# A change to a kernel

A Trainium2 kernel in raw Bass. Each change is traced through the code before it is run; then its result is given, and at the end why.

## The inputs

From the reference program:

~~~python
kernel_name = 'mk_gnn_preln_d1_gnn_r16_8da1f6'
~~~

The reference program's inputs, by name, type and shape:

~~~text
x: float32 [6250, 64]
src: int32 [206250]
dst: int32 [206250]
edge_attr_64: float32 [206250, 64]
L0_gnn_enc_node_w: float32 [64, 64]
L0_gnn_enc_node_b: float32 [64]
L0_gnn_enc_edge_w: float32 [64, 64]
L0_gnn_enc_edge_b: float32 [64]
L0_gnn_ln_g: float32 [4, 64]
L0_gnn_ln_b: float32 [4, 64]
L0_gnn_mlp1_w: float32 [4, 64, 128]
L0_gnn_mlp1_b: float32 [4, 128]
L0_gnn_mlp_ln_g: float32 [4, 128]
L0_gnn_mlp_ln_b: float32 [4, 128]
L0_gnn_mlp2_w: float32 [4, 128, 64]
L0_gnn_mlp2_b: float32 [4, 64]
L0_gnn_t: float32 [4]
~~~

## The kernel

This version passes the check below. Parts that the changes do not touch are left out, as marked.

~~~python
import concourse.bass as bass
from concourse import mybir
from contextlib import ExitStack
N_NODES = 6250
N_EDGES = 206250
C = 64
BANK = 512
C2 = 2 * C
LAYERS = 4
P = 128
STREAMS = 4
LANES = 32
N = 256
W = 2 * N
BLOCKS = N // LANES
CHUNKS = 202
PAIRS = CHUNKS // 2
N2 = 2 * N
W2 = 2 * W
QUADS = CHUNKS // 4
SLOT_PAIRS = (QUADS + 1, QUADS)
assert CHUNKS % 4 == 2
QUARTER = CHUNKS * N
# ... lines 24 to 30 stand in the diff
GROUPS = TILES // GROUP
assert GROUPS * GROUP == TILES
WIDTHS = (4, 7, 7, 7, 7, 7, 6, 4)
NODE_GROUPS = len(WIDTHS)
FIRST = tuple(sum(WIDTHS[:i]) for i in range(NODE_GROUPS))
assert sum(WIDTHS) == TILES and max(WIDTHS) <= GROUP
FIND = 512
FIND_BLOCKS = EDGE_ROWS // FIND
SEEK = TILES + 2
assert FIND_BLOCKS * FIND == EDGE_ROWS
PIECES = 6
TARGETS = 3
EMPTY_ROW = EDGE_ROWS
# ... lines 44 to 49 stand in the diff
def build_program(nc, x, src, dst, dst_blocks, few, ids, attr, enc_w, edge_w, w1, w2, rows, columns, final_row, consts, out):
    f32, bf16, i32 = mybir.dt.float32, mybir.dt.bfloat16, mybir.dt.int32
    ALU = mybir.AluOpType
    ACT = mybir.ActivationFunctionType
    AXIS = mybir.AxisListType
    ds = bass.ds
# ... lines 56 to 80 stand in the diff
        w1_s = sb("w1_s", [C + 1, C2])
        w2_s = sb("w2_s", [C2, C + 2])
        rows_s = sb("rows_s", [P, 3 * C])
# ... lines 84 to 95 left out
        dst_i = sb("dst_i", [P, COLS + 1], i32)
        resets_s = sb("resets_s", [P, COLS], bf16)
        few_i = sb("few_i", [P, FIND_BLOCKS - 1 + PIECES], i32)
# ... lines 99 to 101 left out
        ids_i = sb("ids_i", [P, 3], i32)
        ids_f = sb("ids_f", [P, 3])
        seek = sb("seek", [P, SEEK])
        found = sb("found", [P, 2, SEEK])
        block_i = sb("block_i", [P, SEEK], i32)
        find_tmp = sb("find_tmp", [P, 10, SEEK])
# ... lines 108 to 126 stand in the diff
        arena = sb("arena", [P, TILES * C2])
        ends = arena[:, :].rearrange("p (t w) -> p t w", t=TILES)
        found_rows = [arena[:, 2048 + FIND * i:2048 + FIND * i + FIND].bitcast(i32) for i in range(GROUP)]
        x_s = sb("x_s", [P, TILES * C])
        h = sb("h", [P, TILES * C])
        tab = sb("tab", [P, TILES * C])
# ... lines 133 to 150 left out
        head_parts = sb("head_parts", [HEADS, 4])
        head_m = sb("head_m", [HEADS, 2])
# ... lines 153 to 158 left out
        psum = ctx.enter_context(nc.psum_tensor("psum", [P, 8 * BANK], f32))
        logit = [psum[:, BANK * s:BANK * s + W] for s in range(2)]
        weight = [psum[:, BANK * (2 + s):BANK * (2 + s) + W] for s in range(2)]
        wmsg = psum[:, 4 * BANK:4 * BANK + W]
# ... lines 163 to 165 left out
        heads_ps = psum[0:TARGETS, 4 * BANK + 6 * P:4 * BANK + 6 * P + 2 * HEADS]
# ... lines 167 to 193 left out
        reset_in = [sem(f"reset_in{s}") for s in range(2)]
        product_done = sem("product_done")
        product_copied = sem("product_copied")
        product_out = [sem(f"product_out{u}") for u in range(2)]
        turn_done = sem("turn_done")
        summed = sem("summed")
        message_done = sem("message_done")
        logit_done = sem("logit_done")
        scanned = sem("scanned")
        diff_done = sem("diff_done")
        relu_done = sem("relu_done")
        exps_done = sem("exps_done")
        weighted = sem("weighted")
# ... lines 207 to 214 stand in the diff
        counted = sem("counted")
        shifted = sem("shifted")
        end_steps = sem("end_steps")
# ... lines 218 to 224 stand in the diff
        head_done = sem("head_done")
        tail_ps = sem("tail_ps")
        merge_steps = sem("merge_steps")
# ... lines 228 to 256 left out
        pool_passed = sem("pool_passed")
# ... lines 258 to 261 left out
        def wait(eng, s, count):
            if not (isinstance(count, int) and count <= 0):
                eng.wait_ge(s, count)
        def hold(eng, passed, s, count):
            if not (isinstance(count, int) and count <= 0):
                eng.wait_ge(s, count)
                eng.sem_inc(passed, 1)
        def chunk_quads(eng, layer, body, tail=2):
# ... lines 270 to 276 left out
        def pair_quads(eng, layer, body, tail):
            for u in range(2):
                body(layer * CHUNKS + 2 * u, u, 0, u)
            with eng.Fori(1, (PAIRS - tail) // 2) as j:
                for u in range(2):
                    body(layer * CHUNKS + 4 * j + 2 * u, 2 * j + u, j, u)
            for m in range(PAIRS - tail, PAIRS):
# ... lines 284 to 288 left out
        def halves(columns):
            return columns.rearrange("p (q w) -> p q w", q=2)
        def pairs_before(layer, j, u):
            return SLOT_PAIRS[u] * layer + j
        def table_stores(layer):
            return 16 * (GROUPS + NODE_GROUPS * layer)
        def all_layers(eng, body):
            body(0)
            with eng.Fori(1, LAYERS) as layer:
# ... lines 298 to 301 left out
        def _(sp):
            def load_params(layer):
                sp.dma_start(w1_s[:, :], w1[layer]).then_inc(params_in, 16)
                sp.dma_start(w2_s[:, :], w2[layer]).then_inc(params_in, 16)
                sp.dma_start(rows_s[:, :], rows[layer]).then_inc(params_in, 16)
# ... lines 307 to 320 stand in the diff
            sp.dma_start(few_i[:, :], few.to_broadcast([P, FIND_BLOCKS - 1 + PIECES])).then_inc(seek_in, 16)
            sp.dma_start(ids_i[:, :], ids).then_inc(seek_in, 16)
            sp.dma_start(cst[:, :], consts).then_inc(const_in, 16)
            sp.dma_start(x_s[:, :], x).then_inc(x_in, 16)
            sp.dma_start(encw_s[:, :], enc_w).then_inc(const_in, 16)
            sp.dma_start(dst_i[:, :], dst).then_inc(dst_in, 16)
            sp.dma_start(columns_s[:, :], columns).then_inc(const_in, 16)
            sp.dma_start(final_s[:, :], final_row).then_inc(const_in, 16)
# ... lines 329 to 351 stand in the diff
                    sp.wait_ge(rows_ready, n + 2)
                    sp.dma_start(state_v[m], rows_out[u][:, :]).then_inc(rows_stored[u], 16)
                def pair(n, m, j, u):
# ... lines 355 to 373 stand in the diff
                        store_rows(n, m, u)
                pair_quads(sp, layer, pair, tail=LEAD + 2 if isinstance(layer, int) else 3)
                sp.wait_ge(merged_ready, layer + 1)
# ... lines 377 to 381 left out
            layer_body(0)
            with sp.Fori(1, LAYERS) as layer:
                load_params(layer)
# ... lines 385 to 391 stand in the diff
            sp.dma_start(out, arena[:, 0:TILES * C]).then_inc(out_stored, 16)
            sp.wait_ge(out_stored, 16)
# ... lines 394 to 401 stand in the diff
        @block.gpsimd
        def _(pool):
            for t in range(SEEK):
                hold(pool, pool_passed, block_found, t // GROUP + 1)
                hold(pool, pool_passed, counted, t - GROUP + 1)
                pool.indirect_dma_start(
                    found_rows[t % GROUP], None, dst_blocks,
                    bass.IndirectOffsetOnAxis(ap=block_i[:, t:t + 1], axis=0)).then_inc(block_in[t % GROUP], 16)
            def layer_body(layer):
                hold(pool, pool_passed, table_out, table_stores(layer))
                def chunk(n, k, j, i, last):
# ... lines 413 to 419 stand in the diff
                        pool.indirect_dma_start(
                            gathered[u][:, at:at + C], None, table,
# ... lines 422 to 436 stand in the diff
                    pool.indirect_dma_start(
                        head_rows[:, C2 * i:C2 * i + C2], None, state[0:EDGE_ROWS, :],
                        bass.IndirectOffsetOnAxis(ap=head_row_i[0:TARGETS, i:i + 1], axis=0)).then_inc(heads_in, 16)
                hold(pool, pool_passed, empty_out, 16)
                if isinstance(layer, int):
                    pool.wait_ge(end_ready, 1)
                hold(pool, pool_passed, merged_stored, 16 * (layer + 1))
                for i in range(NODE_GROUPS):
                    for tile in range(FIRST[i], FIRST[i] + WIDTHS[i]):
                        pool.indirect_dma_start(
                            ends[:, tile, :], None, state,
                            bass.IndirectOffsetOnAxis(ap=end_i[:, tile:tile + 1], axis=0)).then_inc(ends_part[i], 16)
            all_layers(pool, layer_body)
        @block.tensor
        def _(pe):
            def products(n, j, u, st):
                if st == 0:
                    pe.wait_ge(attr_in[u], 16 * (j + 1))
                wait(pe, product_copied, n)
                for q in range(2):
                    for half in range(2):
                        at, col = N2 * half + N * st, P * (2 * q + half)
                        last = pe.matmul(made_ps[:, N * q:N * q + N], edgew_s[:, col:col + P], attr_s[u][:, at:at + N],
# ... lines 460 to 464 left out
            with pe.Fori(0, GROUPS) as g:
                hold(pe, pe_passed, enc["pre"], g + 1)
# ... lines 467 to 477 left out
            for i in range(2):
                pe.matmul(small_ps[:, TILES * i:TILES * i + TILES], down, found[:, i, 0:TILES], start=True, stop=False,
                          skip_group_check=True)
                last = pe.matmul(small_ps[:, TILES * i + 1:TILES * i + TILES], wrap, found[:, i, 0:TILES - 1], start=False,
# ... lines 482 to 484 left out
            def layer_body(layer):
                pe.wait_ge(mix_ready, layer + 1)
                hold(pe, pe_passed, params_in, 48 * (layer + 1))
                pe.matmul(small_ps[0:C + 1, 0:C2], mix[:, :], w1_s[:, :], start=True, stop=True).then_inc(mixed, 1)
                if isinstance(layer, int):
# ... lines 490 to 514 left out
                def hidden(i):
                    n = layer * NODE_GROUPS + i
                    pe.wait_ge(preT_copied, n + 1)
                    wait(pe, norm_ready, n)
# ... lines 519 to 529 left out
                def conv(i):
                    n = layer * NODE_GROUPS + i
                    pe.wait_ge(normT_ready, n + 1)
                    wait(pe, h_added, n)
# ... lines 534 to 547 left out
        def _(act):
            def copy_products(u, st):
                act.activation(made_s[u][:, W * st:W * st + W], made_ps, ACT.Copy).then_inc(product_copied, 1)
# ... lines 551 to 563 left out
            def encode_tail(g, last):
# ... lines 565 to 567 left out
                act.activation(preT[0:C, :], preT_ps[0:C, :], ACT.Copy).then_inc(enc["Tcopy"], 1)
# ... lines 569 to 571 left out
                act.activation(tab[:, ds(g * GROUP * C, GROUP * C)], conv_ps, ACT.Copy).then_inc(enc["z"], 1)
# ... lines 573 to 578 left out
            for u in range(2):
                act.activation(idx_s[u][:, :], idx_all[:, 2 * BLOCKS * u:2 * BLOCKS * u + 2 * BLOCKS], ACT.Copy).then_inc(idx_ready, 1)
            for n in range(4, 6):
                act.wait_ge(product_done, n + 1)
                act.wait_ge(product_out[0], 16)
                copy_products(0, n % 2)
            def layer_body(layer):
                def copy_idx(m, u):
                    act.activation(idx_s[u][:, :], idx_all[:, ds(m * 2 * BLOCKS, 2 * BLOCKS)], ACT.Copy).then_inc(idx_ready, 1)
# ... lines 588 to 610 stand in the diff
                    act.activation(decay[s][:, :], decay[s][:, :], ACT.Exp, scale=-1.0)
                    act.activation(weight[s], weight[s], ACT.Exp, scale=-1.0).then_inc(exps_done, 1)
                    if s == 1:
                        following = 2 * j + u + 2
                        copy_idx(u if isinstance(j, int) and following >= PAIRS else following, u)
                    if isinstance(layer, int) and (not isinstance(k, int) or k + 2 * LEAD < CHUNKS):
                        if s == 0:
                            act.wait_ge(product_out[1 - u], 16 * (j + 1 + u))
                        act.wait_ge(product_done, n + 2 * LEAD + 1)
# ... lines 620 to 624 left out
                def copy_pre(i):
                    n = layer * NODE_GROUPS + i
                    act.wait_ge(preT_done, n + 1)
                    wait(act, hid_done, n)
                    act.activation(preT[0:C, 0:WIDTHS[i] * P], preT_ps[0:C, 0:WIDTHS[i] * P], ACT.Copy).then_inc(preT_copied, 1)
# ... lines 630 to 639 left out
                def scale_hidden(i):
                    n = layer * NODE_GROUPS + i
                    act.wait_ge(rstd1_done, n + 1)
                    wait(act, normT_done, n)
                    for j in range(WIDTHS[i]):
                        last = act.activation(norm[:, C2 * j:C2 * j + C2], hid_ps[:, C2 * j:C2 * j + C2], ACT.Copy,
                                              scale=rstd1[:, j:j + 1])
                    last.then_inc(norm_ready, 1)
                def relu_norm(i):
                    n = layer * NODE_GROUPS + i
                    act.wait_ge(normT_done, n + 1)
                    wait(act, conv_done, n)
# ... lines 652 to 670 left out
        def _(v):
            v.memset(eps_ln[:, :], EPS_LN)
            v.memset(preT[C:C + 1, :], 1.0)
            v.memset(empty[:, 0:C], 1.0)
            v.memset(empty[:, C:C2], -EPS_MSG)
            v.memset(h[:, :], 0.0)
            v.memset(run[1][:, :], 0.0).then_inc(made, 1)
            v.wait_ge(seek_in, 32)
            v.tensor_copy(few_f[:, :], few_i[:, :])
            v.tensor_copy(ids_f[:, :], ids_i[:, :]).then_inc(seek_steps, 1)
            v.wait_ge(const_in, 80)
            v.tensor_copy(seek[:, 0:TILES], node_ids)
            v.wait_ge(seek_steps, 1)
            v.tensor_tensor(seek[:, TILES:SEEK], ids_f[:, 0:2], seek_off, ALU.add).then_inc(seek_steps, 1)
# ... lines 685 to 687 left out
            v.tensor_tensor(piece_bias[:, 4:6], piece_bias[:, 4:6], head_tmp[:, 0, :], ALU.mult).then_inc(seek_steps, 1)
            v.wait_ge(seek_steps, 5)
            v.tensor_scalar(piece_bias[:, :], piece_bias[:, :], BIG, -BIG, ALU.mult, ALU.add).then_inc(seek_steps, 1)
# ... lines 691 to 699 left out
            def count_in_blocks(group):
                for t in group:
                    v.wait_ge(block_in[t % GROUP], 16 * (t // GROUP + 1))
                    wait(v, counted, t - 1)
# ... lines 704 to 707 left out
            def mark_resets():
# ... lines 709 to 714 left out
                v.tensor_scalar(resets_s[:, :], apart, -BIG, None, ALU.mult).then_inc(resets_made, 1)
# ... lines 716 to 719 left out
            for g in range(GROUPS):
                for i in range(GROUP):
                    at = (g * GROUP + i) * C
                    last = v.bn_stats(stats[:, 6 * i:6 * i + 6], x_s[:, at:at + C])
# ... lines 724 to 730 left out
                wait(v, enc["pre"], g)
                v.reciprocal(rstd[:, :], dev[:, :]).then_inc(enc["rstd"], 1)
                v.wait_ge(enc["rstd"], g + 1)
                v.scalar_tensor_tensor(shift[:, :], means(moments), -1.0, rstd[:, :], ALU.mult,
                                       ALU.mult).then_inc(enc["shift"], 1)
# ... lines 736 to 738 left out
            v.tensor_tensor(x_s[:, :].rearrange("p (t c) -> p t c", c=C), x_s[:, :].rearrange("p (t c) -> p t c", c=C),
                            final_s[:, :].unsqueeze(1).to_broadcast([P, TILES, C]), ALU.add)
            q1, q2, q3 = (float(QUARTER * i) for i in range(1, 4))
# ... lines 742 to 746 left out
            upto, first, last_in, first_in, odd, even_at, odd_at, row, part, has = (find_tmp[:, i, 0:TILES] for i in range(10))
            v.scalar_tensor_tensor(upto_all, found[:, 0, :], float(FIND), found[:, 1, :], ALU.mult, ALU.add).then_inc(end_steps, 1)
            v.wait_ge(end_steps, 1)
            at, sign, off, low, lane = (head_tmp[:, i, :] for i in range(5))
            v.tensor_scalar(at, upto_all[:, TILES:SEEK], q1, q3, ALU.max, ALU.min).then_inc(end_steps, 1)
            v.wait_ge(end_steps, 2)
            v.tensor_tensor(at, at, head_sign, ALU.mult).then_inc(end_steps, 1)
            v.wait_ge(end_steps, 3)
            v.tensor_tensor(at, at, head_off, ALU.add).then_inc(end_steps, 1)
            v.wait_ge(end_steps, 4)
            at_i, pair_i, low_i, lane_i, block_at = (head_place[:, i, :] for i in range(5))
            v.tensor_copy(at_i, at).then_inc(end_steps, 1)
            v.wait_ge(end_steps, 5)
            v.tensor_scalar(pair_i, at_i, 9, None, ALU.logical_shift_right)
            v.tensor_scalar(low_i, at_i, N2 - 1, None, ALU.bitwise_and)
            v.tensor_scalar(lane_i, at_i, LANES - 1, None, ALU.bitwise_and)
            v.tensor_scalar(block_at, at_i, 5, 2 * BLOCKS - 1, ALU.logical_shift_right, ALU.bitwise_and).then_inc(end_steps, 1)
            v.wait_ge(end_steps, 6)
            v.tensor_copy(at, pair_i)
            v.tensor_copy(low, low_i)
# ... lines 767 to 779 stand in the diff
            v.wait_ge(shifted, 1)
            v.tensor_copy(has, small_ps[:, TILES:2 * TILES]).then_inc(end_steps, 1)
            v.wait_ge(end_steps, 11)
            v.scalar_tensor_tensor(first, small_ps[:, 0:TILES], float(FIND), has, ALU.mult, ALU.add)
# ... lines 784 to 787 left out
            v.tensor_scalar(first_in, first, q1, None, ALU.is_ge)
            v.tensor_tensor(has, upto, first, ALU.is_gt).then_inc(end_steps, 1)
# ... lines 790 to 792 left out
            v.scalar_tensor_tensor(first_in, first, q2, first_in, ALU.is_ge, ALU.add).then_inc(end_steps, 1)
            v.wait_ge(end_steps, 14)
            v.scalar_tensor_tensor(first_in, first, q3, first_in, ALU.is_ge, ALU.add)
            v.scalar_tensor_tensor(even_at, last_in, -float(QUARTER), upto, ALU.mult, ALU.add)
            v.scalar_tensor_tensor(odd_at, last_in, float(QUARTER), first, ALU.mult, ALU.subtract).then_inc(end_steps, 1)
# ... lines 798 to 800 left out
            v.scalar_tensor_tensor(odd_at, odd_at, float(QUARTER), odd, ALU.add, ALU.mult).then_inc(end_steps, 1)
# ... lines 802 to 804 left out
            at_i, pair_i, lane_i, block_at = (place[:, i, 0:TILES] for i in range(4))
# ... lines 806 to 808 left out
            v.tensor_scalar(lane_i, at_i, LANES - 1, None, ALU.bitwise_and)
# ... lines 810 to 815 left out
            v.scalar_tensor_tensor(row, odd, float(STREAMS * N2 // N2), last_in, ALU.mult, ALU.add)
            v.scalar_tensor_tensor(even_at, odd_at, float(2 * BLOCKS), even_at, ALU.mult, ALU.add)
            v.tensor_tensor(part, first_in, last_in, ALU.is_ge).then_inc(end_steps, 1)
            v.wait_ge(end_steps, 22)
            v.scalar_tensor_tensor(row, row, float(N2), even_at, ALU.mult, ALU.add)
            v.tensor_tensor(odd, first_in, last_in, ALU.is_lt).then_inc(end_steps, 1)
            v.wait_ge(end_steps, 23)
            v.tensor_tensor(row, row, part, ALU.mult)
            v.scalar_tensor_tensor(odd, first_in, float(MERGED_ROW), odd, ALU.add, ALU.mult).then_inc(end_steps, 1)
            v.wait_ge(end_steps, 24)
            v.tensor_tensor(row, row, odd, ALU.add).then_inc(end_steps, 1)
            v.wait_ge(end_steps, 25)
            v.scalar_tensor_tensor(row, row, -float(EMPTY_ROW), has, ALU.add, ALU.mult).then_inc(end_steps, 1)
# ... lines 829 to 836 stand in the diff
                v.tensor_tensor(bias_col[:, :], columns_s[:, ds(layer * 6, 2)], columns_s[:, ds(layer * 6 + 2, 2)],
                                ALU.add).then_inc(columns_ready, 1)
                hold(v, dve_passed, columns_ready, layer + 1)
                v.tensor_scalar(mix[0:C, C:C + 1], columns_s[0:C, ds(layer * 6 + 5, 1)], EPS_MSG, None, ALU.add).then_inc(mix_ready, 1)
                hold(v, dve_passed, params_in, 48 * (layer + 1))
                v.tensor_scalar(neg_beta[:, :], beta_row, -1.0, None, ALU.mult)
                v.tensor_scalar(mean_junk[:, 0:C], w2_s[:, 0:C], -1.0 / C, 0.0, ALU.mult, ALU.add, accum_out=neg_means[:, 0:1])
                v.tensor_scalar(mean_junk[:, C:C2], b2_row, -1.0 / C, 0.0, ALU.mult, ALU.add,
                                accum_out=neg_means[:, 1:2]).then_inc(prepare_steps, 1)
                hold(v, dve_passed, prepare_steps, steps + 1)
                v.tensor_scalar(w2c_s[:, :], w2_s[:, 0:C], neg_means[:, 0:1], None, ALU.add)
                v.tensor_scalar(b2c_row[:, :], b2_row, neg_means[:, 1:2], None, ALU.add)
                hold(v, dve_passed, mixed, layer + 1)
                v.tensor_scalar(mean_junk[0:C + 1, :], small_ps[0:C + 1, 0:C2], -1.0 / C2, 0.0, ALU.mult, ALU.add,
                                accum_out=neg_means[0:C + 1, 2:3]).then_inc(prepare_steps, 1)
# ... lines 852 to 862 stand in the diff
                    s, u, st = i % 2, i // 2, i % 2
                    if st == 0:
                        v.wait_ge(edges_in[u], 16 * (pairs_before(layer, j, u) + 1))
                    v.wait_ge(turn_done, n + 1)
                    v.tensor_tensor(turned[s], turned[s], edges[u][:, W * st:W * st + W], ALU.add).then_inc(summed, 1)
# ... lines 868 to 899 stand in the diff
                                             run[1 - s][:, N * q + N - 1:N * q + N], ALU.mult, ALU.add)
                    v.wait_ge(weighted, n + 1)
                    for q in range(2):
                        last = v.tensor_tensor_scan(run[s][:, W + N * q:W + N * q + N], decay[s][:, N * q:N * q + N],
                                                    wmsg[:, N * q:N * q + N], run[1 - s][:, W + N * q + N - 1:W + N * q + N],
                                                    ALU.mult, ALU.add)
                    last.then_inc(accumulated, 1)
                def turn_sums(n, j, i):
                    s, u, st = i % 2, i // 2, i % 2
                    v.wait_ge(accumulated, n + 1)
                    if st == 0:
                        wait(v, rows_stored[u], 16 * pairs_before(layer, j, u))
                    v.transpose(rows_out[u][:, 2 * W * st:2 * W * st + 2 * W].rearrange("p (b x c) -> p x b c", x=4, c=LANES),
                                run[s][:, :]).then_inc(rows_ready, 1)
                def chunk(n, k, j, i, last):
                    early = isinstance(k, int) and k < 2
# ... lines 916 to 920 left out
                        add_products(*following)
                    differences(n, i, last)
# ... lines 923 to 932 stand in the diff
                chunk_quads(v, layer, chunk)
                sums_end = run[1][:, :].rearrange("p (x w) -> p x w", w=N)[:, :, N - 1]
                v.tensor_copy(tails[:, 2:6], sums_end).then_inc(tail_ready, 1)
                hv = h[:, :].rearrange("p (t c) -> p t c", c=C)
                v.tensor_tensor(hv, hv, b2c_row[:, :].unsqueeze(1).to_broadcast([P, TILES, C]), ALU.add).then_inc(b2_added, 1)
                hold(v, dve_passed, heads_in, 96 * (layer + 1))
                v.scalar_tensor_tensor(head_m[:, :], head_parts[:, 0:2], t_col[0:HEADS, :], head_parts[:, 2:4], ALU.mult,
                                       ALU.max).then_inc(head_done, 1)
                v.wait_ge(tail_ps, layer + 1)
                def by_piece(columns):
                    return columns.rearrange("p (q g c) -> p g q c", q=2, c=LANES)
                def split(columns):
                    return columns.rearrange("p (g q c) -> p g q c", q=2, c=LANES)
                full = 4 * C
                v.tensor_tensor(split(merge_arg[:, 0:full]), by_piece(tails_ps[:, 0:2 * P]),
                                piece_bias[0:TARGETS, 0:4].unsqueeze(2).unsqueeze(3).to_broadcast([TARGETS, 4, 2, LANES]), ALU.add)
                v.tensor_tensor(split(merge_arg[:, full:6 * C]), by_piece(heads_ps),
                                piece_bias[0:TARGETS, 4:6].unsqueeze(2).unsqueeze(3).to_broadcast([TARGETS, 2, 2, LANES]),
# ... lines 951 to 955 left out
                v.tensor_tensor(pieces, pieces, merge_max[:, :].unsqueeze(1).to_broadcast([TARGETS, PIECES, C]),
                                ALU.subtract).then_inc(merge_args, 1)
                v.wait_ge(merge_exps, layer + 1)
                for i in range(2):
                    v.tensor_tensor(split(merge_sum[:, PIECES * C * i:PIECES * C * i + full]),
                                    by_piece(tails_ps[:, 2 * P * (i + 1):2 * P * (i + 2)]), split(merge_arg[:, 0:full]), ALU.mult)
                last = v.tensor_tensor(merge_sum[:, :].rearrange("p (x k c) -> p x k c", x=2, c=C)[:, :, 4:6, :],
                                       head_rows[:, :].rearrange("p (k x c) -> p x k c", x=2, c=C),
                                       pieces[:, 4:6, :].unsqueeze(1).to_broadcast([TARGETS, 2, 2, C]), ALU.mult)
# ... lines 965 to 969 left out
                hold(v, dve_passed, gamma_ready, layer + 1)
                hold(v, dve_passed, b2_added, layer + 1)
                def aggregate(i):
                    n, w = layer * NODE_GROUPS + i, WIDTHS[i]
                    hold(v, dve_passed, ends_part[i], 16 * w * (layer + 1))
# ... lines 975 to 978 left out
                    v.tensor_tensor(q, rows[:, :, C:C2], q, ALU.mult).then_inc(quot_steps, 1)
                    v.wait_ge(quot_steps, 2 * n + 2)
                    wait(v, preT_done, n - 1)
                    v.tensor_tensor(pre[i % 2][:, 0:w * C], quot_ps[:, 0:w * C], tab[:, tiles(i, C)], ALU.add).then_inc(pre_ready, 1)
                def invert_hidden(i):
                    n, w = layer * NODE_GROUPS + i, WIDTHS[i]
                    hold(v, dve_passed, dev1_ready, n + 1)
                    v.reciprocal(rstd1[:, 0:w], dev1[:, 0:w]).then_inc(rstd1_done, 1)
                def add_conv(i):
# ... lines 988 to 991 left out
                    for j in range(w):
                        at = C * (FIRST[i] + j)
# ... lines 994 to 999 left out
                def next_table(i):
# ... lines 1001 to 1004 left out
                    for j in range(w):
                        at = C * (FIRST[i] + j)
# ... lines 1007 to 1010 left out
                    v.tensor_tensor(tab[:, tiles(i, C)].rearrange("p (t c) -> p t c", c=C),
                                    quot_ps[:, 0:w * C].rearrange("p (t c) -> p t c", c=C),
                                    neg_beta[:, :].unsqueeze(1).to_broadcast([P, w, C]), ALU.max).then_inc(tab_ready, 1)
# ... lines 1014 to 1023 left out
            v.wait_ge(tab_ready, NODE_GROUPS * LAYERS)
            v.tensor_tensor(arena[:, 0:TILES * C], tab[:, :], x_s[:, :], ALU.add).then_inc(out_ready, 1)
def kernel(**inputs):
    import numpy as np
# ... lines 1028 to 1030 left out
    def arr(name):
        return np.asarray(inputs[name])
    pad_nodes, pad_edges = TILES * P - N_NODES, EDGE_ROWS - N_EDGES
    x = np.concatenate([arr("x"), np.zeros((pad_nodes, C), np.float32)])
    src = np.concatenate([arr("src"), np.zeros(pad_edges, np.int32)])
    dst = np.concatenate([arr("dst"), np.full(pad_edges, N_NODES, np.int32)])
    attr = np.concatenate([arr("edge_attr_64"), np.zeros((pad_edges, C), np.float32)])
    streams = lambda a: np.stack([q if i % 2 == 0 else q[::-1] for i, q in enumerate(np.split(a, STREAMS))])
    at = [QUARTER * i for i in range(STREAMS)]
    pieces = dst[[at[1] - 1, at[1], at[3] - 1, at[3], at[2] - 1, at[2]]]
    few = np.concatenate([dst[FIND - 1:-FIND:FIND], pieces])[None]
    ids = np.zeros((P, 3), np.int32)
    ids[:, 0:2] = dst[at[2]]
    ids[:LANES, 0] = dst[at[2] - 1]
    ids[:TARGETS, 2] = dst[[at[1] - 1, at[2], at[3]]]
    dst_blocks = dst.reshape(FIND_BLOCKS, FIND)
    src, dst, attr = streams(src), streams(dst), streams(attr)
    stream_end = np.full((STREAMS, 1), -1, np.int32)
    windows = np.lib.stride_tricks.sliding_window_view(np.concatenate([dst, stream_end], axis=1), COLS + 1, axis=1)
    g = {k[len("L0_gnn_"):]: arr(k) for k in inputs if k.startswith("L0_gnn_")}
    wide = lambda a: np.broadcast_to(a[..., None, :], a.shape[:-1] + (P, a.shape[-1]))
    edge_w = np.zeros((2, C, 2, 2, STREAMS, LANES), np.float32)
    for i in range(2):
        for pair in range(2):
            edge_w[i, :, :, pair, 2 * pair + i, :] = g["enc_edge_w"].reshape(C, 2, LANES)
    lane = np.arange(P)
    first_head = lane < LANES
    both = lambda a, b: np.stack([a, b], axis=1)
    full = lambda value: np.full(P, value)
    wrap = np.zeros((P, P))
    wrap[P - 1, 0] = 1
    consts = np.concatenate([
        np.eye(P), np.eye(P, k=1), wrap, lane[:, None] + P * np.arange(TILES)[None],
# ... lines 1064 to 1071 stand in the diff
    on_lanes = lambda a: np.tile(a.reshape(LAYERS, 2, LANES), (1, 1, STREAMS))
    on_channels = np.concatenate([incoming_beta, np.zeros((LAYERS, P - C), np.float32)], axis=1)
    columns = np.concatenate([
        on_lanes(incoming_beta), on_lanes(per_layer(g["enc_edge_b"])), wide(g["t"][:, None])[:, None, :, 0], on_channels[:, None]], axis=1)
    data = {
        "x": x.reshape(TILES, P, C).transpose(1, 0, 2).reshape(P, TILES * C),
        "src": src.reshape(STREAMS, CHUNKS, BLOCKS, LANES).transpose(0, 3, 1, 2).reshape(P, CHUNKS * BLOCKS),
# ... lines 1079 to 1082 left out
        "attr": attr.reshape(2, 2, PAIRS, N2, C).transpose(2, 1, 4, 0, 3).reshape(PAIRS, P, W2),
        "enc_w": np.concatenate([g["enc_node_w"], g["enc_node_b"][None]]),
        "edge_w": edge_w.reshape(P, 4 * P),
        "w1": np.concatenate([g["mlp1_w"], g["mlp1_b"][:, None]], axis=1),
        "w2": np.concatenate([g["mlp2_w"], g["mlp_ln_g"][:, :, None], g["mlp_ln_b"][:, :, None]], axis=2),
        "rows": np.concatenate([wide(following(g["ln_g"])), wide(following(g["ln_b"])), wide(g["mlp2_b"])], axis=2),
        "columns": columns.reshape(6 * LAYERS, P).T,
# ... lines 1090 to 1092 left out
    data = {f"in_{k}": np.ascontiguousarray(a) for k, a in data.items()}
    nc = bacc.Bacc("TRN2", target_bir_lowering=False, num_devices=1)
    args = [nc.dram_tensor(k, a.shape, _mybir.dt.from_np(a.dtype), kind="ExternalInput").ap() for k, a in data.items()]
    out = nc.dram_tensor("out_nodes", (P, TILES * C), _mybir.dt.float32, kind="ExternalOutput").ap()
    build_program(nc, *args, out)
    result = run_bass_kernel_spmd(nc, [data], core_ids=[0]).results[0]["out_nodes"]
    return result.reshape(P, TILES, C).transpose(1, 0, 2).reshape(TILES * P, C)[:N_NODES]
~~~

## The check

Each version is built for the chip and then run in the instruction-level simulator with its race detector on. The run must end, and the outputs must be finite and agree with the reference within bounds. A version can fail by a data race, a semaphore race, a deadlock, NaN or inf, wrong values, a read of memory that it has not written, or a refusal by the build. The simulator fills memory that was never written with NaN and refuses most reads of bytes that still belong to an earlier tile. The race detector takes semaphore waits and drains, with what follows from them, as order. Queue order serves between TensorE's matmuls and transposes, except in the row-tile case below; on another engine it does not order a compute instruction's write after an earlier compute instruction's read, whatever the distance. It also counts as data races, when nothing orders them, two engines on one PSUM bank and 32-partition quadrant, reads included; two matmuls from different row tiles of one tiling mode into one bank and quadrant; and two Pool instructions in which different Q7 cores both read or both write the same 16 partitions, the cores being counted from each operand's start partition. A wait on an engine's compute instruction covers its earlier compute instructions. Most reads of SBUF or PSUM bytes last written under another tensor's name are refused, padding included.

## Change 1, to the kernel above

~~~diff
--- before.py
+++ after.py
@@ -24,7 +24,9 @@
 EDGE_ROWS = STREAMS * QUARTER
 COLS = EDGE_ROWS // P
 assert COLS * P == EDGE_ROWS and EDGE_ROWS >= N_EDGES
-RING = 4 * N + 1
+RUN = N2 + 1
+TRACK = 4 * RUN
+EDGE_COLS = W2 + N2 // 2
 LEAD = 3
 TILES = -(-N_NODES // P)
 GROUP = 7
@@ -44,6 +46,8 @@
 MERGED_ROW = EDGE_ROWS + 1
 STATE_ROWS = MERGED_ROW + TARGETS
 HEADS = 2 * LANES
+TRACK_PARTS = 4
+TRACK_ROWS = HEADS // TRACK_PARTS
 EPS_MSG = 1e-7
 EPS_LN = 1e-5
 BIG = 1e38
@@ -56,25 +60,24 @@
     table = nc.dram_tensor("node_table", (TILES * P, C), f32, kind="Internal").ap()
     state = nc.dram_tensor("edge_state", (STATE_ROWS, C2), f32, kind="Internal").ap()
     resets = nc.dram_tensor("resets", (P, COLS), bf16, kind="Internal").ap()
-    edge_rows = nc.dram_tensor("edge_rows", (PAIRS, P, W2), f32, kind="Internal").ap()
-    head_msg = nc.dram_tensor("head_msg", (PAIRS * HEADS * W2, 1), f32, kind="Internal").ap()
-    head_max = nc.dram_tensor("head_max", (PAIRS * HEADS * W2, 1), f32, kind="Internal").ap()
+    edge_rows = nc.dram_tensor("edge_rows", (PAIRS, P, EDGE_COLS), f32, kind="Internal").ap()
+    tracks = nc.dram_tensor("tracks", (HEADS * PAIRS * TRACK, 1), f32, kind="Internal").ap()
     table_v = table.rearrange("(t p) c -> p t c", p=P)
     state_v = state[0:EDGE_ROWS, :].rearrange("(m p r) c -> m p (r c)", m=PAIRS, p=P)
     resets_v = resets.rearrange("(g q) n -> g (q n)", g=STREAMS).rearrange("g (m n) -> m g n", n=N2)
-    head_msg_v = head_msg.rearrange("(m p w) o -> m p (w o)", m=PAIRS, p=HEADS)
-    head_max_v = head_max.rearrange("(m p q w) o -> m p q (w o)", m=PAIRS, p=HEADS, q=2)
+    tracks_v = tracks.rearrange("(a m p w) o -> m a p (w o)", a=TRACK_PARTS, m=PAIRS, w=TRACK)
     ctx = ExitStack()
     with ctx:
         def sb(name, shape, dt=f32):
             return ctx.enter_context(nc.sbuf_tensor(name, shape, dt))
         def sem(name):
             return ctx.enter_context(nc.semaphore(name))
-        cst = sb("cst", [P, 3 * P + TILES + 10])
+        cst = sb("cst", [P, 3 * P + TILES + 12])
         ident, down, wrap = (cst[:, P * i:P * i + P] for i in range(3))
         node_ids = cst[:, 3 * P:3 * P + TILES]
-        seek_off, head_sign, head_off, head_base, head_row_base = (
-            cst[:, 3 * P + TILES + 2 * i:3 * P + TILES + 2 * i + 2] for i in range(5))
+        seek_off, head_sign, head_off, head_row_base = (
+            cst[:, 3 * P + TILES + 2 * i:3 * P + TILES + 2 * i + 2] for i in range(4))
+        head_base = cst[:, 3 * P + TILES + 8:3 * P + TILES + 12]
         encw_s = sb("encw_s", [C + 1, C])
         edgew_s = sb("edgew_s", [P, 4 * P])
         columns_s = sb("columns_s", [P, 6 * LAYERS])
@@ -108,19 +111,22 @@
         place = sb("place", [P, 4, SEEK], i32)
         end_i = sb("end_i", [P, TILES], i32)
         head_tmp = sb("head_tmp", [P, 5, 2])
+        head_at = sb("head_at", [P, 4])
         head_place = sb("head_place", [P, 5, 2], i32)
-        head_i = sb("head_i", [P, 2], i32)
+        head_i = sb("head_i", [P, 4], i32)
         head_row_i = sb("head_row_i", [P, 2], i32)
         piece_bias = sb("piece_bias", [P, PIECES])
         gathered = [sb(f"gathered{u}", [P, W2]) for u in range(2)]
-        edges = [sb(f"edges{u}", [P, W2]) for u in range(2)]
+        edges = [sb(f"edges{u}", [P, EDGE_COLS]) for u in range(2)]
         attr_s = [sb(f"attr_s{u}", [P, W2]) for u in range(2)]
-        made_s = [sb(f"made_s{u}", [P, W2]) for u in range(2)]
+        made_s = [sb(f"made_s{u}", [P, EDGE_COLS]) for u in range(2)]
+        made_resets = [made_s[u][:, W2:EDGE_COLS].bitcast(bf16) for u in range(2)]
         idx_all = sb("idx_all", [P, CHUNKS * BLOCKS], i32)
         idx_s = [sb(f"idx_s{u}", [P, 2 * BLOCKS], i32) for u in range(2)]
-        reset_s = [sb(f"reset_s{u}", [P, N2], bf16) for u in range(2)]
-        message = [sb(f"message{u}", [P, W2]) for u in range(2)]
-        maxima = sb("maxima", [P, 2 * RING])
+        reset_s = [edges[u][:, W2:EDGE_COLS].bitcast(bf16) for u in range(2)]
+        track = [sb(f"track{u}", [P, TRACK]) for u in range(2)]
+        message = [track[u][:, 0:2 * RUN] for u in range(2)]
+        maxima = [track[u][:, 2 * RUN:4 * RUN] for u in range(2)]
         decay = [sb(f"decay{s}", [P, W]) for s in range(2)]
         run = [sb(f"run{s}", [P, 2 * W]) for s in range(2)]
         rows_out = [sb(f"rows_out{u}", [P, 2 * 2 * W]) for u in range(2)]
@@ -207,8 +213,7 @@
         accumulated = sem("accumulated")
         rows_ready = sem("rows_ready")
         rows_stored = [sem(f"rows_stored{s}") for s in range(2)]
-        msg_stored = [sem(f"msg_stored{s}") for s in range(2)]
-        max_stored = [sem(f"max_stored{s}") for s in range(2)]
+        track_stored = [sem(f"track_stored{s}") for s in range(2)]
         seek_steps = sem("seek_steps")
         block_found = sem("block_found")
         block_in = [sem(f"block_in{i}") for i in range(GROUP)]
@@ -218,7 +223,6 @@
         end_ready = sem("end_ready")
         head_ready = sem("head_ready")
         carry_ready = sem("carry_ready")
-        carry_moved = sem("carry_moved")
         tail_steps = sem("tail_steps")
         tail_ready = sem("tail_ready")
         heads_in = sem("heads_in")
@@ -307,14 +311,15 @@
             def load_attr(m, u):
                 wait(sp, product_done, 2 * m - 2)
                 sp.dma_start(attr_s[u][:, :], attr[m]).then_inc(attr_in[u], 16)
-            def store_products(m, u):
+            def load_resets(m, u):
+                sp.dma_start(made_resets[u],
+                             resets_v[m].unsqueeze(1).to_broadcast([STREAMS, LANES, N2])).then_inc(reset_in[u], 16)
+            def store_products(m, j, u):
                 sp.wait_ge(product_copied, 2 * m + 2)
+                sp.wait_ge(reset_in[u], 16 * (j + 1))
                 sp.dma_start(edge_rows[m], made_s[u][:, :]).then_inc(product_out[u], 16)
             def load_edges(m, u):
                 sp.dma_start(edges[u][:, :], edge_rows[m]).then_inc(edges_in[u], 16)
-            def load_resets(m, u):
-                sp.dma_start(reset_s[u][:, :],
-                             resets_v[m].unsqueeze(1).to_broadcast([STREAMS, LANES, N2])).then_inc(reset_in[u], 16)
             sp.dma_start(edgew_s[:, :], edge_w).then_inc(const_in, 16)
             load_attr(0, 0)
             load_attr(1, 1)
@@ -329,23 +334,25 @@
             sp.dma_start(idx_all[:, :], src).then_inc(idx_in, 16)
             load_params(0)
             for u in range(2):
-                store_products(u, u)
                 load_attr(2 + u, u)
             sp.wait_ge(made, 1)
             sp.dma_start(state[EMPTY_ROW:EMPTY_ROW + 1, :], empty[:, :]).then_inc(empty_out, 16)
-            for u in range(2):
-                sp.wait_ge(product_out[u], 16)
-                load_edges(u, u)
             sp.wait_ge(resets_made, 1)
             sp.dma_start(resets, resets_s[:, :]).then_inc(resets_out, 16)
             sp.wait_ge(resets_out, 16)
             for u in range(2):
                 load_resets(u, u)
+            for u in range(2):
+                store_products(u, 0, u)
+            for u in range(2):
+                sp.wait_ge(product_out[u], 16)
+                load_edges(u, u)
+                load_resets(2 + u, u)
             with sp.Fori(0, GROUPS) as g:
                 sp.wait_ge(enc["z"], g + 1)
                 sp.dma_start(table_v[:, ds(g * GROUP, GROUP), :],
                              tab[:, ds(g * GROUP * C, GROUP * C)].rearrange("p (t c) -> p t c", c=C)).then_inc(table_out, 16)
-            store_products(2, 0)
+            store_products(2, 1, 0)
             load_attr(4, 0)
             def layer_body(layer):
                 def store_rows(n, m, u):
@@ -355,19 +362,17 @@
                     known = isinstance(j, int)
                     after = u if known and m + 2 >= PAIRS else m + 2
                     if isinstance(layer, int):
+                        if not known or m + 2 < PAIRS:
+                            sp.wait_ge(product_out[u], 16 * (j + 2))
+                        if not known or m + LEAD + 1 < PAIRS:
+                            load_resets(m + LEAD + 1, u)
                         if not known or m + LEAD < PAIRS:
-                            store_products(m + LEAD, 1 - u)
+                            store_products(m + LEAD, j + 1 + u, 1 - u)
                         if not known or m + LEAD + 2 < PAIRS:
                             load_attr(m + LEAD + 2, 1 - u)
-                    sp.wait_ge(summed, n + 2)
-                    if isinstance(layer, int) and not (known and m + 2 >= PAIRS):
-                        sp.wait_ge(product_out[u], 16 * (j + 2))
+                    sp.wait_ge(scanned, n + 2)
                     load_edges(after, u)
-                    sp.wait_ge(message_done, n + 2)
-                    sp.dma_start(head_msg_v[m], message[u][LANES:LANES + HEADS, :]).then_inc(msg_stored[u], 16)
-                    sp.wait_ge(scanned, n + 2)
-                    load_resets(after, u)
-                    sp.dma_start(head_max_v[m], halves(maxima[LANES:LANES + HEADS, :])[:, :, N2 * u:N2 * u + N2]).then_inc(max_stored[u], 16)
+                    sp.dma_start(tracks_v[m], track[u][LANES:LANES + HEADS, :]).then_inc(track_stored[u], 16)
                     if not (isinstance(m, int) and m == 0):
                         store_rows(n - 2, m - 1, 1 - u)
                     if isinstance(m, int) and m == PAIRS - 1:
@@ -385,7 +390,7 @@
                 layer_body(layer)
             for u in range(2):
                 sp.wait_ge(edges_in[u], 16 * (pairs_before(LAYERS, 0, u) + 1))
-                sp.wait_ge(reset_in[u], 16 * (pairs_before(LAYERS, 0, u) + 1))
+                sp.wait_ge(reset_in[u], 16 * SLOT_PAIRS[u])
                 sp.wait_ge(attr_in[u], 16 * SLOT_PAIRS[u])
                 sp.wait_ge(product_out[u], 16 * SLOT_PAIRS[u])
             sp.wait_ge(out_ready, 1)
@@ -394,8 +399,7 @@
             sp.wait_ge(table_out, table_stores(LAYERS))
             for u in range(2):
                 sp.wait_ge(rows_stored[u], 16 * SLOT_PAIRS[u] * LAYERS)
-                sp.wait_ge(msg_stored[u], 16 * SLOT_PAIRS[u] * LAYERS)
-                sp.wait_ge(max_stored[u], 16 * SLOT_PAIRS[u] * LAYERS)
+                sp.wait_ge(track_stored[u], 16 * SLOT_PAIRS[u] * LAYERS)
             sp.wait_ge(merged_stored, 16 * LAYERS)
             sp.wait_ge(empty_out, 16)
             sp.wait_ge(resets_out, 16)
@@ -413,7 +417,6 @@
                     u, st = i // 2, i % 2
                     if st == 0:
                         hold(pool, pool_passed, idx_ready, PAIRS * layer + (2 if isinstance(k, int) and k == 0 else 2 * j + u + 1))
-                        hold(pool, pool_passed, turn_done, n - 2)
                     for b in range(BLOCKS):
                         at = W * st + C * b
                         col = BLOCKS * st + b
@@ -422,15 +425,13 @@
                             bass.IndirectOffsetOnAxis(ap=idx_s[u][:, col:col + 1], axis=0)).then_inc(rows_in[i], 16)
                 chunk_quads(pool, layer, chunk)
                 for u in range(2):
-                    hold(pool, pool_passed, msg_stored[u], 16 * SLOT_PAIRS[u] * (layer + 1))
-                    hold(pool, pool_passed, max_stored[u], 16 * SLOT_PAIRS[u] * (layer + 1))
+                    hold(pool, pool_passed, track_stored[u], 16 * SLOT_PAIRS[u] * (layer + 1))
                 if isinstance(layer, int):
                     pool.wait_ge(head_ready, 1)
-                for i, values in enumerate((head_msg, head_max)):
-                    for q in range(2):
-                        pool.indirect_dma_start(
-                            head_parts[:, 2 * i + q:2 * i + q + 1], None, values,
-                            bass.IndirectOffsetOnAxis(ap=head_i[0:HEADS, q:q + 1], axis=0)).then_inc(heads_in, 16)
+                for i in range(4):
+                    pool.indirect_dma_start(
+                        head_parts[:, i:i + 1], None, tracks,
+                        bass.IndirectOffsetOnAxis(ap=head_i[0:HEADS, i:i + 1], axis=0)).then_inc(heads_in, 16)
                 for u in range(2):
                     hold(pool, pool_passed, rows_stored[u], 16 * SLOT_PAIRS[u] * (layer + 1))
                 for i in range(2):
@@ -588,23 +589,21 @@
                 def messages(n, j, i):
                     s, u, st = i % 2, i // 2, i % 2
                     act.wait_ge(summed, n + 1)
-                    wait(act, weighted, n - 3)
                     if st == 0:
-                        wait(act, msg_stored[u], 16 * pairs_before(layer, j, u))
+                        wait(act, track_stored[u], 16 * pairs_before(layer, j, u))
                     for q in range(2):
-                        at = N2 * q + N * st
+                        at = RUN * q + N * st
                         last = act.activation(message[u][:, at:at + N], turned[s][:, N * q:N * q + N], ACT.Relu,
                                               bias=bias_col[:, q:q + 1])
                     last.then_inc(message_done, 1)
                     act.wait_ge(message_done, n + 1)
-                    act.activation(halves(logit[s]), halves(message[u][:, :])[:, :, N * st:N * st + N], ACT.Copy,
+                    act.activation(halves(logit[s]), halves(message[u])[:, :, N * st:N * st + N], ACT.Copy,
                                    scale=t_col[:, :]).then_inc(logit_done, 1)
                 def chunk(n, k, j, i, last):
                     s, u = i % 2, i // 2
                     if not last:
                         messages(n + 1, j + 1 if i == 3 else j, (i + 1) % 4)
                     act.wait_ge(diff_done, n + 1)
-                    wait(act, accumulated, n - 1)
                     act.activation(decay[s][:, :], logit[s], ACT.Relu, scale=-1.0)
                     act.activation(weight[s], logit[s], ACT.Relu).then_inc(relu_done, 1)
                     act.wait_ge(relu_done, n + 1)
@@ -767,13 +766,13 @@
             v.tensor_copy(lane, lane_i)
             v.tensor_copy(off, block_at).then_inc(end_steps, 1)
             v.wait_ge(end_steps, 7)
-            v.scalar_tensor_tensor(sign, at[:, 0:1].to_broadcast([P, 2]), float(HEADS * W2), head_base, ALU.mult, ALU.add)
+            v.scalar_tensor_tensor(head_at[:, :], at[:, 0:1].to_broadcast([P, 4]), float(TRACK_ROWS * TRACK), head_base, ALU.mult, ALU.add)
             v.scalar_tensor_tensor(lane, lane, float(2 * BLOCKS), off, ALU.mult, ALU.add).then_inc(end_steps, 1)
             v.wait_ge(end_steps, 8)
-            v.tensor_tensor(sign, sign, low[:, 0:1].to_broadcast([P, 2]), ALU.add)
+            v.tensor_tensor(head_at[:, :], head_at[:, :], low[:, 0:1].to_broadcast([P, 4]), ALU.add)
             v.scalar_tensor_tensor(at, at, float(STREAMS * N2), lane, ALU.mult, ALU.add).then_inc(end_steps, 1)
             v.wait_ge(end_steps, 9)
-            v.tensor_copy(head_i[:, :], sign)
+            v.tensor_copy(head_i[:, :], head_at[:, :])
             v.tensor_tensor(at, at, head_row_base, ALU.add).then_inc(end_steps, 1)
             v.wait_ge(end_steps, 10)
             v.tensor_copy(head_row_i[:, :], at).then_inc(head_ready, 1)
@@ -829,8 +828,8 @@
             v.wait_ge(end_steps, 26)
             v.tensor_scalar(end_i[:, :], row, float(EMPTY_ROW), None, ALU.add).then_inc(end_ready, 1)
             def layer_body(layer):
-                v.memset(maxima[:, 0:1], -BIG)
-                v.memset(maxima[:, RING:RING + 1], -BIG).then_inc(carry_ready, 1)
+                v.memset(maxima[0][:, 0:1], -BIG)
+                v.memset(maxima[0][:, RUN:RUN + 1], -BIG).then_inc(carry_ready, 1)
                 hold(v, dve_passed, carry_ready, layer + 1)
                 steps = 2 * layer
                 v.tensor_scalar(t_col[:, :], columns_s[:, ds(layer * 6 + 4, 1)], 1.0, None, ALU.mult)
@@ -852,11 +851,9 @@
                 hold(v, dve_passed, prepare_steps, steps + 2)
                 v.tensor_scalar(w1c_s[:, :], small_ps[0:C + 1, 0:C2], neg_means[0:C + 1, 2:3], None, ALU.add).then_inc(weights_ready, 1)
                 hold(v, dve_passed, weights_ready, layer + 1)
-                ring = halves(maxima[:, :])
                 def turn_edges(n, j, i):
                     s, u, st = i % 2, i // 2, i % 2
                     v.wait_ge(rows_in[i], 16 * BLOCKS * (pairs_before(layer, j, u) + 1))
-                    wait(v, message_done, n - 1)
                     v.transpose(turned[s].rearrange("p (q b e) -> p b q e", q=2, e=LANES),
                                 gathered[u][:, W * st:W * st + W]).then_inc(turn_done, 1)
                 def add_products(n, j, i):
@@ -868,32 +865,31 @@
                 def run_maxima(n, j, i):
                     s, u, st = i % 2, i // 2, i % 2
                     v.wait_ge(logit_done, n + 1)
-                    if st == 0:
-                        v.wait_ge(reset_in[u], 16 * (pairs_before(layer, j, u) + 1))
-                    if i == 0 and not (isinstance(j, int) and j == 0):
-                        wait(v, max_stored[0], 16 * pairs_before(layer, j, 0))
-                        v.tensor_copy(ring[:, :, 0], ring[:, :, 4 * N]).then_inc(carry_moved, 1)
-                        v.wait_ge(carry_moved, QUADS * layer + j)
-                    elif i < 2:
-                        wait(v, max_stored[i], 16 * pairs_before(layer, j, i))
+                    carried = maxima[u] if st == 1 or (i == 0 and isinstance(j, int) and j == 0) else maxima[1 - u]
+                    carry_at = N if st == 1 else (0 if carried is maxima[u] else N2)
+                    if carried is not maxima[u]:
+                        v.tensor_copy(halves(maxima[u])[:, :, 0], halves(carried)[:, :, N2])
                     for q in range(2):
-                        at = RING * q + N * i
-                        last = v.tensor_tensor_scan(maxima[:, at + 1:at + 1 + N], logit[s][:, N * q:N * q + N],
-                                                    reset_s[u][:, N * st:N * st + N], maxima[:, at:at + 1], ALU.max, ALU.add)
+                        at = RUN * q + N * st + 1
+                        last = v.tensor_tensor_scan(maxima[u][:, at:at + N], logit[s][:, N * q:N * q + N],
+                                                    reset_s[u][:, N * st:N * st + N],
+                                                    carried[:, RUN * q + carry_at:RUN * q + carry_at + 1], ALU.max, ALU.add)
                     last.then_inc(scanned, 1)
                 def differences(n, i, last):
                     s = i % 2
-                    before = ring[:, :, N * i:N * i + N]
+                    u, st = i // 2, i % 2
+                    before = halves(maxima[u])[:, :, N * st:N * st + N]
                     v.wait_ge(scanned, n + 1)
                     if last:
                         v.tensor_tensor(tails[:, 0:2], halves(logit[s])[:, :, N - 1], before[:, :, N - 1], ALU.max).then_inc(tail_steps, 1)
                         v.wait_ge(tail_steps, layer + 1)
                     v.tensor_tensor(halves(logit[s]), before, halves(logit[s]), ALU.subtract).then_inc(diff_done, 1)
-                def run_sums(n, i):
+                def run_sums(n, i, first):
                     s, u, st = i % 2, i // 2, i % 2
                     v.wait_ge(exps_done, n + 1)
-                    wait(v, accumulated, n)
-                    v.tensor_tensor(halves(wmsg), halves(message[u][:, :])[:, :, N * st:N * st + N], halves(weight[s]),
+                    if first:
+                        wait(v, accumulated, n)
+                    v.tensor_tensor(halves(wmsg), halves(message[u])[:, :, N * st:N * st + N], halves(weight[s]),
                                     ALU.mult).then_inc(weighted, 1)
                     for q in range(2):
                         v.tensor_tensor_scan(run[s][:, N * q:N * q + N], decay[s][:, N * q:N * q + N], weight[s][:, N * q:N * q + N],
@@ -923,10 +919,10 @@
                     if not early:
                         turn_sums(n - 2, j if i >= 2 else j - 1, (i + 2) % 4)
                     if not (isinstance(k, int) and k == 0):
-                        run_sums(n - 1, (i + 3) % 4)
+                        run_sums(n - 1, (i + 3) % 4, early)
                     if last:
                         turn_sums(n - 1, j, i - 1)
-                        run_sums(n, i)
+                        run_sums(n, i, False)
                         turn_sums(n, j, i)
                 turn_edges(layer * CHUNKS, 0, 0)
                 add_products(layer * CHUNKS, 0, 0)
@@ -1064,8 +1060,9 @@
         both(-1.0 * first_head, full(0)),
         both(np.where(first_head, -1, 1), full(1)),
         both(np.where(first_head, at[2] - 1, -at[2] - 1), full(-at[2] - 1)),
-        both(lane * W2, lane * W2 + N2),
-        both(full(N2), full(2 * N2))], axis=1).astype(np.float32)
+        both(full(N2), full(2 * N2)),
+        (lane // TRACK_ROWS * PAIRS * TRACK_ROWS + lane % TRACK_ROWS)[:, None] * TRACK + RUN * np.arange(4)[None]],
+        axis=1).astype(np.float32)
     following = lambda a: np.roll(a, -1, axis=0)
     incoming_beta = np.concatenate([np.zeros((1, C), np.float32), g["ln_b"][1:]])
     per_layer = lambda a: np.broadcast_to(a, (LAYERS, C))
~~~

### Trace

1. Hunks in order.
- `RING` gives way to `RUN` = 513, `TRACK` = 2052, `EDGE_COLS` = 1280; `TRACK_PARTS` = 4, `TRACK_ROWS` = 16.
- DRAM: `edge_rows` widens to 1280; `head_msg` and `head_max` merge into `tracks`, viewed as `tracks_v`; `cst` gains 2 columns; `head_base` is 4 wide.
- SBUF: `head_at`, `head_i` [P,4]; `edges` and `made_s` widen; `made_resets` and `reset_s` are bf16 views of their tails; `message` and `maxima` are views of `track[u]`.
- Semaphores: `track_stored` replaces `msg_stored` and `max_stored`; `carry_moved` goes.
- SP: resets load into `made_resets`; `store_products` waits on `reset_in`; the prologue is reordered; `pair` waits on `scanned` and stores `track[u]`; final counts change.
- Pool: the `turn_done` hold goes; four gathers from `tracks`.
- ACT: the waits on `weighted` and `accumulated` go; stride `RUN`.
- DVE: head indices, memsets on `maxima[0]`, the `message_done` wait goes, a new carry copy, a conditional `accumulated` wait.
- Host constants are reordered.

2. `reset_in` counts. Does `16 * (j + 1)` match? The prologue issues `load_resets(u, u)` (16), `store_products(u, 0, u)` waits 16, `load_resets(2 + u, u)` makes 32, and `store_products(2, 1, 0)` waits 32. Pair m=0 stores m=3 with argument 1 on slot 1 (32); m=1 stores m=4 with argument 2 on slot 0 (48, loaded at m=0). Slot 0 gets the even pairs of 0..100, 51 loads; slot 1 gets 50. These equal `SLOT_PAIRS` = (51, 50). In `pair`, each load into `made_resets[u]` follows `product_out[u] >= 16 * (j + 2)`, the store of m+2 from that slot. Counts and order hold.

3. Prologue cycles. `store_products(u, 0, u)` now sits behind `resets_made`, a DVE step after `dst_in`. `load_attr(2 + u, u)` waits for `product_done` >= 2 and 4, and PE waits for `product_copied`, which ACT gives without `product_out` until n=4. The PE and ACT prologue order is partly left out; the printed lines show no cycle.

4. `edges[u]` reload. The scan reads `reset_s[u]` inside `edges[u]`, so the load waits on `scanned >= n + 2`, which also covers the earlier `add_products`. `run_maxima` lost its `reset_in` wait, but `add_products` waits on `edges_in[u]` for the same pair earlier on DVE. Both directions are closed.

5. Removed Pool hold on `turn_done >= n - 2`. Gathers of pair m overwrite `gathered[u]`, read by the transposes of chunks 2m−4 and 2m−3. Pool still waits on `idx_ready` = m+1, given by the `copy_idx` in ACT chunk 2m−3 after `act.wait_ge(diff_done, n + 1)`. That DVE instruction follows both transposes. Pairs 0 and 1 of a later layer sit behind `table_out`. The chain survives.

6. Removed ACT waits. `messages(n)` overwrites `message[u]`, read by `run_sums(n - 4)`. DVE chunk c issues the add for c+1, `differences(c)`, `turn_sums(c - 2)`, `run_sums(c - 1)`. `summed >= n + 1` comes from chunk n−1, after `run_sums(n - 4)` in chunk n−3: covered. ACT chunk n overwrites `decay[s]` and `weight[s]`, read by `run_sums(n - 2)` in DVE chunk n−1; `diff_done >= n + 1` comes from chunk n, which is later: covered.

7. Removed `message_done >= n - 1` in `turn_edges(n)`. `turned[s]` was read by `messages(n - 2)`. `run_maxima(n - 2)` waits on `logit_done >= n - 1`, which ACT gives after those reads. Lines 916 to 920, which place `turn_edges`, are left out; if it runs one chunk ahead as the add does, that wait precedes it.

8. `accumulated` wait. `turn_sums(n - 2)` waits on `accumulated >= n - 1` just before `run_sums(n - 1)`, which is the old count. Early chunks keep the explicit wait. At the last chunk `turn_sums(n - 1)` waits for n before `run_sums(n)`. Nothing is lost.

9. `track[u]` against its store. ACT waits on `track_stored[u]` before the messages at st=0; DVE writes `maxima[u]` after `logit_done`, which follows. The layer-start memsets follow `heads_in`, behind Pool's hold on `track_stored`. The store waits on `scanned >= n + 2`, which follows `logit_done` and so the message writes. Ordering holds here.

10. The carry copy. At st=0 it reads column 512 of `maxima[1-u]`, written by the scan of chunk n−1; `differences(n - 1)` waits on `scanned >= n`. Whether that wait precedes `run_maxima(n)` is decided in lines 916 to 920, left out; the old copy of `ring[:, :, 4 * N]` and the old scan seed had the same need with no wait of their own. It writes column 0, read in `differences(n)` after `scanned >= n + 1`, which covers the earlier copy. The earlier read of column 0 by `differences(n - 4)` is covered through `diff_done`, ACT and `logit_done`.

11. Which bytes of `track[u]` are written before the store reads all 2052 columns? `message[u]` is columns 0..1025. ACT writes `at = RUN * q + N * st`, width 256: q=0 gives 0..255 and 256..511; q=1 gives 513..768 and 769..1024. Columns 512 and 1025 get no write, and the printed memsets touch only `maxima[0]` columns 0 and 513 (track columns 1026 and 1539). `maxima[u]` is full: column 0 by memset or copy, 1..512 by the scans. So `sp.dma_start(tracks_v[m], track[u][LANES:LANES + HEADS, :])` at m=0 reads two columns per partition that nothing wrote. The stated check counts a read of memory that was not written as a failure, and refuses most reads of bytes last written under another name, padding included. Allocation is by one `ExitStack`, with no sign of another tensor having held those bytes. The simulator is stated to fill such memory with NaN; whether a DMA copy of it is refused is not stated further. The old stores read only written bytes, so the passing code gives no cover.

12. Do those columns reach a result? The gather offset is pair·16·2052 + base + `low`, with `low` in 0..511 and piece offsets 0, 513, 1026, 1539. Message pieces read up to column 511 and 1024; maxima pieces read columns 0..511 of each run, the same "before" values as the old ring. The gaps are never selected, although the gather's source operand is the whole `tracks` tensor.

13. Head indices. For lanes below 64 the offset is ((a·101 + m)·16 + p)·2052 + w, the `tracks_v` layout; the largest is below 64·101·2052 = 13,264,128 < 2^24, exact in fp32. Lanes 64..127 exceed 2^24 but only `head_i[0:HEADS]` is used. Host order (seek, sign, off, row base, 4-wide base) matches the `cst` slices: 8 + 4 = 12.

14. Shapes and space. The store pairs a [4,16,2052] destination with a [64,2052] source, equal in count; the builder's handling is unseen. The bf16 views start at byte 4096 and hold 512 elements. SBUF grows by 4096 − 2048 for resets, and `track` takes 16,416 bytes against 8192 + 8200: about 2 KiB more.

15. Weighing. Steps 2 to 10 close every removed wait on the printed lines. The one fault certain on every schedule is step 11: the first `track[0]` store reads never-written columns 512 and 1025. It either trips the unwritten-read check at once or carries NaN into `tracks`, which step 12 shows no output selects. The forecast is a failure by the unwritten read, with a pass the next most likely outcome if a DMA may carry the fill, and NaN in `tracks` behind that.

Verdict before the run: it reads memory that it has not written, or goes out of bounds (chance of passing: 36 in 100).

### Result

The version read memory that it had not written, or went out of bounds.

~~~text
RuntimeError: Attempt to read data for sbuf tensor track0 (id: 53) accessed memory that's partially uninitialized
~~~

## Trying a fix

Step 11 found it: `track0` in the message is `track[0]`, whose columns 512 and 1025 lie between the message writes of `RUN` = 513, and `sp.dma_start(tracks_v[m], track[u][LANES:LANES + HEADS, :])` reads all 2052. `track[1]` has the same gaps, so both need one write.

~~~diff
--- before.py
+++ after.py
@@ -674,4 +674,6 @@
             v.memset(empty[:, C:C2], -EPS_MSG)
             v.memset(h[:, :], 0.0)
+            for u in range(2):
+                v.memset(halves(message[u])[:, :, N2], 0.0)
             v.memset(run[1][:, :], 0.0).then_inc(made, 1)
             v.wait_ge(seek_in, 32)
~~~

The two memsets fill columns 512 and 1025 of both tracks. They precede every scan on DVE, so the store's wait on `scanned` covers them; no later write touches these columns, and no count or space total changes. The remaining risk is a race that the early stop hid, above all at the carry copy, whose preceding wait rests on left-out lines. The other removed waits recount as covered, so a pass is likely. Chance of passing: 85 in 100.

The patched version passed the check.

The pass confirms that unwritten columns were what stopped the run and that no race lay hidden behind them; it does not show that the padding matters, and the patched version was not run on a chip. The gathers select no gap column, so the memsets quiet the check while the results stay as they were. Nothing of the change is given up. The forecast that the other removed waits "recount as covered" rests, for `turn_edges`, on left-out lines too.

## Why change 1 failed

The deciding rule comes from the check and the message: a DMA's read of SBUF that covers any unwritten byte is refused, even when no result uses that byte. Before the change, `message[u]` was stored at width 1024, all of it written by ACT, so the store had no padding to read.

On a chip (not run) the store would copy stale bytes into `tracks`. The gather offsets add `low`, masked with `N2 - 1` to 0..511, to run starts 0, 513, 1026 and 1539, so the gaps are never selected. By the code, only the checker objects.

The trace in hindsight. The forecast before the first run was right, and step 11 decided it. One number is false: step 13, "Lanes 64..127 exceed 2^24". Lane 64 starts at 4·101·16·2052 = 13,264,128, below 2^24 = 16,777,216; lanes 64..79 end below 16,580,160, and only lanes from 80 can pass it. Step 15 also says too much with "Steps 2 to 10 close every removed wait on the printed lines": by step 7's own words, the wait removed from `turn_edges` is closed only if lines 916 to 920, which are left out, place the call as assumed.

The result settles step 11's doubt: a DMA read of partly unwritten SBUF is refused rather than carried on as NaN. The build accepted step 14's shapes. Steps 3, 7 and 10 rested on left-out lines; the patched version keeps the waits as the change left them, so the check accepted them: no deadlock for step 3, no race for steps 7 and 10.

To carry over. When buffers are merged into one tensor with a padded stride and a DMA stores the whole row, list the columns each writer covers and check that the padding columns either get a write before the first store or stay out of what it reads.
